# A change to a kernel

A Trainium2 kernel in Tile for eight cores. Each change is traced through the code before it is run; then its result is given, and at the end why.

## The inputs

From the reference program:

~~~python
kernel_name = 'mk_adj_resnorm_d4_adj_r2_b09a2d'
~~~

The reference program's inputs, by name, type and shape, before any split over the cores:

~~~text
x: bfloat16 [1354, 128]
adj: bfloat16 [1354, 1354]
L0_gnn_Wq: bfloat16 [1024, 128]
L0_gnn_Wk: bfloat16 [1024, 128]
L0_gnn_Wv: bfloat16 [1024, 128]
L0_gnn_Wo: bfloat16 [128, 1024]
L1_gnn_W: bfloat16 [128, 128]
L1_gnn_b: bfloat16 [128]
L2_gnn_kernel: bfloat16 [128, 128]
L2_gnn_bias: bfloat16 [128]
L3_gnn_v_node_feats: bfloat16 [4096, 128]
L3_gnn_uv_W1: bfloat16 [128, 128]
L3_gnn_uv_b1: bfloat16 [128]
L3_gnn_uv_W2: bfloat16 [128, 128]
L3_gnn_uv_b2: bfloat16 [128]
L3_gnn_uv_W3: bfloat16 [128, 128]
L3_gnn_uv_b3: bfloat16 [128]
L3_gnn_vu_W1: bfloat16 [128, 128]
L3_gnn_vu_b1: bfloat16 [128]
L3_gnn_vu_W2: bfloat16 [128, 128]
L3_gnn_vu_b2: bfloat16 [128]
L3_gnn_vu_W3: bfloat16 [128, 128]
L3_gnn_vu_b3: bfloat16 [128]
~~~

## The kernel

This version passes the check below.

~~~python
from contextlib import ExitStack, nullcontext
import math
import numpy as np
import ml_dtypes
import concourse.bass as bass
from concourse import mybir
from concourse.kernels.custom_comms import mesh
BF = mybir.dt.bfloat16
F32 = mybir.dt.float32
ACT = mybir.ActivationFunctionType
ALU = mybir.AluOpType
N, D, H, C = 1354, 128, 16, 8
L = 170
MP = 124
T = 11
GROUPS = [list(range(8))]
LIMIT = 76.0
SCALE = 128 ** -0.5
def input_shard_spec():
    return {}
def _consts():
    cb = np.zeros((128, 320), np.float32)
    cb[:, :128] = np.eye(128)
    cb[:, 128:256] = 1.0 / 128
    for p in range(128):
        for t in range(T):
            cb[p, 256 + t] = 1.0 if 11 * p + t < N else 0.0
        for i in range(16):
            cb[p, 272 + i] = 0.0 if (i % 2 == 1 and p >= 84 and (i // 2) % 4 < 3) else 1.0
        for v in range(4):
            cb[p, 288 + v] = 1.0 if (p // 8) % 4 == v else 0.0
        for r in range(8):
            cb[p, 304 + 2 * r] = 1.0 if r % 4 > 0 else 0.0
            cb[p, 305 + 2 * r] = 1.0 if r % 4 < 3 else 0.0
    cf = np.eye(128, dtype=np.float32) - 1.0 / 128
    return cb.astype(ml_dtypes.bfloat16), cf
def kernel(tc, ins, outs):
    nc = tc.nc
    out = outs[0]
    x, adj = ins["x"], ins["adj"]
    pid = nc.sync.partition_id()
    off = nc.sync.snap((pid * 677) // 4)
    base = nc.sync.snap((pid % 4) * 32)
    base_s = nc.scalar.snap((nc.scalar.partition_id() % 4) * 32)
    pid_v = nc.vector.partition_id()
    cb_np, cf_np = _consts()
    cbd = nc.inline_tensor(cb_np, name="cb")
    cfd = nc.inline_tensor(cf_np, name="cf")
    NCH = L * 128
    YS = (NCH + 16) * 8
    ybuf = nc.dram_tensor("ybuf", [3 * YS], BF)
    obuf = nc.dram_tensor("obuf", [(96 + NCH + 128) * 8], BF)
    def dr(t, offset, ap):
        return bass.AP(t, offset, ap)
    def sub(ap, offset, dims):
        return bass.AP(ap.tensor, ap.offset + offset, [ap.ap[0]] + dims)
    with (
        tc.sbuf_pool(name="const", bufs=1) as cp,
        tc.sbuf_pool(name="big", bufs=1) as big,
        ExitStack() as pe_order,
    ):
        cb = cp.tile([128, 320], BF, name="cb")
        cf = cp.tile([128, 128], F32, name="cf")
        ident = cb[:, 0:128]
        onesm = cb[:, 128:256]
        x2 = cp.tile([85, 2, 128], BF, name="x2")
        ar = cp.tile([85, 2, 1364], BF, name="ar")
        xT = cp.tile([128, L], BF, name="xT")
        wq = [cp.tile([128, 8, 128], BF, name=f"w{i}") for i in range(3)]
        wo = cp.tile([128, 1024], BF, name="wo")
        adjm = cp.tile([85, 16, L], BF, name="adjm")
        cbf = cp.tile([128, 64], F32, name="cbf")
        woT = cp.tile([128, 8, 128], BF, name="woT")
        dum = cp.tile([128, 1], F32, name="dum")
        zpad = cp.tile([16, 64], BF, name="zpad")
        warm = cp.tile([128, 128], BF, name="warm")
        ET = big.tile([128, 8, T, L], BF, name="ET")
        kT = [big.tile([128, T, MP], BF, name=f"kT{v}") for v in range(4)]
        kU = big.tile([128, T, MP], BF, name="kU")
        qT = big.tile([128, T * MP], BF, name="qT")
        Vx = big.tile([128, H, T, 32], BF, name="Vx")
        nc.vector.memset(zpad[:], 0.0)
        nc.gpsimd.dma_start(out=wq[2][:], in_=ins["L0_gnn_Wv"][:, :].rearrange("(p b) k -> p b k", b=8))
        nc.scalar.dma_start(out=cb[:], in_=cbd[:, :])
        nc.sync.dma_start(out=x2[:], in_=x[bass.ds(off, L), :].rearrange("(p s) d -> p s d", s=2))
        nc.sync.dma_start(out=ar[:, :, :N], in_=adj[bass.ds(off, L), :].rearrange("(p s) m -> p s m", s=2))
        nc.scalar.dma_start(out=wq[1][:], in_=ins["L0_gnn_Wk"][:, :].rearrange("(p b) k -> p b k", b=8))
        nc.scalar.dma_start(out=wq[0][:], in_=ins["L0_gnn_Wq"][:, :].rearrange("(p b) k -> p b k", b=8))
        nc.vector.memset(warm[:], 0.0)
        nc.vector.memset(ar[:, :, N:], 0.0)
        nc.gpsimd.memset(Vx[:].rearrange("p h t c -> p (h t c)").bitcast(F32), 0.0)
        nc.vector.tensor_copy(cbf[:], cb[:, 256:320])
        pe_order.enter_context(tc.manual_schedule(engines={mybir.EngineType.PE}))
        with (
            tc.psum_pool(name="psS", bufs=2) as psS,
            tc.psum_pool(name="psA", bufs=2) as psA,
        ):
            with tc.sbuf_pool(name="pro", bufs=1) as pro:
                pw = psA.tile([128, 512], F32, name="A")
                for _ in range(36):
                    nc.tensor.matmul(pw[:, :128], warm[:], warm[:], start=True, stop=True)
                nc.gpsimd.dma_start(out=dr(ybuf, NCH * 8, [[YS, 3], [64, 2], [1, 64]]), in_=zpad[:6])
                wT = [pro.tile([128, 1024], BF, name=f"wT{i}") for i in range(3)]
                def wtrans(i):
                    for h_, pool, nm, cpy in ((0, psS, "S", nc.vector.tensor_copy), (1, psA, "A", nc.scalar.copy)):
                        pt = pool.tile([128, 4, 128], BF, name=nm)
                        for b in range(4):
                            nc.tensor.transpose(pt[:, b, :], wq[i][:, 4 * h_ + b, :], ident)
                        cpy(wT[i][:].rearrange("k (j b) -> k b j", b=8)[:, 4 * h_:4 * h_ + 4], pt[:])
                def proj(i, q):
                    Y = (big if i == 2 else pro).tile([85, 2, 1024], BF, name=f"Y{i}")
                    for s_ in range(2):
                        for hlf in range(2):
                            ps = psA.tile([128, 512], F32, name="A")
                            nc.tensor.matmul(ps[:85, :], xT[:, 85 * s_:85 * s_ + 85], wT[i][:, 512 * hlf:512 * hlf + 512], start=True, stop=True)
                            (nc.scalar.copy if hlf else nc.vector.tensor_copy)(Y[:, s_, 512 * hlf:512 * hlf + 512], ps[:85, :])
                    q.dma_start(out=dr(ybuf, i * YS, [[1024, 85], [85 * 1024, 2], [1, 1024]]), in_=Y[:])
                def chunks(i, q, b_):
                    c_ = big.tile([MP, H, 88], BF, name=f"cc{i}")
                    q.dma_start(out=c_[:], in_=dr(ybuf, b_ * 8 + i * YS, [[88, MP], [N * 8, H], [1, 88]]))
                    return c_
                pt = psA.tile([128, 2, 128], BF, name="A")
                for s_ in range(2):
                    nc.tensor.transpose(pt[:, s_, :85], x2[:, s_, :], ident[:85, :85])
                nc.vector.tensor_copy(xT[:].rearrange("k (p s) -> k s p", s=2), pt[:, :, :85])
                wtrans(1)
                wtrans(0)
                proj(1, nc.sync)
                proj(0, nc.sync)
                kc = chunks(1, nc.sync, base)
                qc = chunks(0, nc.sync, base)
                wtrans(2)
                proj(2, nc.sync)
                vc = chunks(2, nc.sync, base)
                def flip(c_, dst):
                    c2 = pro.tile([MP, T, H, 8], BF, name="c2", bufs=2)
                    cv = c_[:].rearrange("p h (t c) -> p t h c", c=8)
                    for t0, nt, cpy in ((0, 6, nc.vector.tensor_copy), (6, 5, nc.scalar.copy)):
                        nc.vector.tensor_copy(c2[:, t0:t0 + nt], cv[:, t0:t0 + nt])
                        p_ = psA.tile([128, 6, 128], BF, name="A")
                        for j in range(nt):
                            nc.tensor.transpose(p_[:, j, :MP], c2[:, t0 + j].rearrange("p h c -> p (h c)"), ident[:MP, :MP])
                        cpy(dst[:, t0:t0 + nt], p_[:, :nt, :MP])
                Em = big.tile([128, T, L], BF, name="Em")
                def expo(t0, nt):
                    pt = psS.tile([128, 12, 2, 128], BF, name="S")
                    for t in range(t0, t0 + nt):
                        for s_ in range(2):
                            nc.tensor.transpose(pt[:MP, t, s_, :85], ar[:, s_, t::T][:, :MP], ident[:85, :85])
                    nc.scalar.activation(
                        Em[:MP, t0:t0 + nt, :].rearrange("p t (l s) -> p t l s", s=2),
                        pt[:MP, t0:t0 + nt, :, :85].rearrange("p t s l -> p t l s"), ACT.Exp, scale=2.0)
                expo(0, 6)
                flip(kc, kU)
                expo(6, 5)
                nc.vector.tensor_scalar(kT[0][:], kU[:], cbf[:, 32:33], None, ALU.mult)
                flip(qc, qT[:].rearrange("c (p t) -> c t p", t=T))
                lock = pro.tile([1, 8], BF, name="lock")
                landed = nc.gpsimd.tensor_copy(lock[:], qc[0:1, 0, 0:8])
                issue_q = tc.issue_after(landed.ins)
                with issue_q:
                  mesh.tile_mesh_allgather_device(
                      tc, ET[:MP].rearrange("p r t l -> p r (t l)"), Em[:MP].rearrange("p t l -> p (t l)"),
                      "R p f -> S p R f", replica_groups=GROUPS)
                for v in range(1, 4):
                    nc.vector.tensor_scalar(kT[v][:], kU[:], cbf[:, 32 + v:33 + v], None, ALU.mult)
                for g in range(4):
                    nc.vector.tensor_tensor(
                        Vx[:MP, g::4, :, 0:8],
                        vc[:, g::4, :].rearrange("p h (t c) -> p h t c", c=8),
                        cbf[:MP, :T].unsqueeze(1).unsqueeze(3).to_broadcast([MP, 4, T, 8]), ALU.mult)
                    nc.vector.tensor_copy(
                        Vx[:MP, g::4, :, 8], cbf[:MP, :T].unsqueeze(1).to_broadcast([MP, 4, T]))
            stat = big.tile([128, 4], BF, name="stat")
            safe = big.tile([1, 1], mybir.dt.int32, name="safe")
            gp = big
            Wall = cp.tile([128, 8, 128], BF, name="Wall")
            brow = cp.tile([1, 8, 128], BF, name="brow")
            onesr = cp.tile([1, L], BF, name="onesr")
            gate = kT[3][:, 0, 0:8]
            nc.gpsimd.tensor_copy(Wall[:, :, 0], gate)
            nc.gpsimd.tensor_copy(brow[:, :, 0], gate[0:1, :])
            nc.gpsimd.tensor_copy(wo[:, 0:8], gate)
            nc.gpsimd.tensor_copy(cf[:, 0:8], gate)
            nc.gpsimd.memset(onesr[:], 1.0)
            nc.sync.dma_start(out=wo[:], in_=ins["L0_gnn_Wo"][:, :])
            nc.sync.dma_start(out=cf[:], in_=cfd[:, :])
            wnames = ["L1_gnn_W", "L2_gnn_kernel"] + [f"L3_gnn_{d}_W{i}" for d in ("uv", "vu") for i in (1, 2, 3)]
            bnames = ["L1_gnn_b", "L2_gnn_bias"] + [f"L3_gnn_{d}_b{i}" for d in ("uv", "vu") for i in (1, 2, 3)]
            W = {}
            for i, nm in enumerate(wnames):
                W[nm] = Wall[:, i, :]
                nc.sync.dma_start(out=Wall[:, i, :], in_=ins[nm][:, :])
            for i, nm in enumerate(bnames):
                nc.sync.dma_start(out=brow[:, i, :], in_=ins[nm][:].unsqueeze(0))
            nc.sync.dma_start(out=dr(obuf, 0, [[48, 16], [1, 48]]), in_=zpad[:, :48])
            nc.sync.dma_start(out=dr(obuf, (96 + H * N) * 8, [[64, 16], [1, 64]]), in_=zpad[:, :64])
            epsc = cp.tile([128, 1], F32, name="epsc")
            halfW = cp.tile([128, 128], BF, name="halfW")
            nc.gpsimd.memset(epsc[:], 1e-5)
            nc.gpsimd.tensor_scalar(halfW[:], W["L1_gnn_W"], 0.5, None, ALU.mult)
            with tc.sbuf_pool(name="att", bufs=4) as att, nullcontext():
                pend = []
                step = [0]
                bg = []
                bg_ok = [0]
                def prep_w():
                    hold = []
                    for b0 in range(0, 8, 2):
                        def tr(b0=b0):
                            if not hold:
                                hold.append(psA.tile([128, 8, 128], BF, name="A"))
                            for b in (b0, b0 + 1):
                                nc.tensor.transpose(hold[0][:, b, :], wo[:, 128 * b:128 * b + 128], ident)
                            if b0 == 6:
                                nc.vector.tensor_copy(woT[:], hold[0][:])
                        bg.append(tr)
                def prep_adj(i0):
                    hold = []
                    for i in range(i0, i0 + 4):
                        def tr(i=i):
                            if not hold:
                                hold.append(psA.tile([85, 4, 2, 128], BF, name="A"))
                            pt = hold[0]
                            o = (677 * (i // 2)) // 4 + 85 * (i % 2)
                            for s_ in range(2):
                                nc.tensor.transpose(pt[:, i - i0, s_, :85], ar[:, s_, o:o + 85], ident[:85, :85])
                            if i == i0 + 3:
                                nc.vector.tensor_tensor(
                                    adjm[:, i0:i0 + 4, :].rearrange("p t (l s) -> p t s l", s=2), pt[:, :, :, :85],
                                    cbf[:85, 16 + i0:20 + i0].unsqueeze(2).unsqueeze(3).to_broadcast([85, 4, 2, 85]), ALU.mult)
                        bg.append(tr)
                def later(d, f):
                    pend.append((step[0] + d, f))
                def tick():
                    step[0] += 1
                    due = [e for e in pend if e[0] <= step[0]]
                    pend[:] = [e for e in pend if e[0] > step[0]]
                    for _, f in due:
                        f()
                    bg_ok[0] += 1
                    if bg and 15 <= bg_ok[0] <= 40 and step[0] > 45:
                        bg.pop(0)()
                def stats(after):
                    nc.gpsimd.memset(stat[:], 0.0)
                    for j, c_ in ((0, qc), (1, kc)):
                        n2 = big.tile([MP, H * T, 8], BF, name="n2")
                        nc.gpsimd.tensor_copy(n2[0:80, 0:8, 0], after[:, 0, 0, :])
                        cv = c_[:].rearrange("p h (t c) -> p (h t) c", c=8)
                        nc.gpsimd.tensor_tensor(n2[:], cv, cv, ALU.mult)
                        for w_ in (4, 2, 1):
                            nc.gpsimd.tensor_tensor(n2[:, :, :w_], n2[:, :, :w_], n2[:, :, w_:2 * w_], ALU.add)
                        nc.vector.reduce_max(stat[:MP, j:j + 1], n2[:, :, 0], mybir.AxisListType.X)
                    amx = big.tile([85, 4], F32, name="amx")
                    nc.vector.tensor_copy(amx[0:80, 0:4], after[:, 0, 0, 0:4])
                    for j in range(4):
                        nc.vector.tensor_reduce(
                            amx[:, j:j + 1], ar[:, j // 2, 682 * (j % 2):682 * (j % 2) + 682], mybir.AxisListType.X, ALU.max,
                            apply_absolute_value=True)
                    nc.vector.reduce_max(stat[:85, 2:3], amx[:], mybir.AxisListType.X)
                    stg = big.tile([128, 8, 4], BF, name="stg")
                    mesh.tile_mesh_allgather_device(tc, stg[:], stat[:], "R p f -> S p R f", replica_groups=GROUPS)
                    stm = big.tile([128, 4], BF, name="stm")
                    nc.vector.reduce_max(stm[:], stg[:].rearrange("p r j -> p j r"), mybir.AxisListType.X)
                    later(40, lambda: bound(stm))
                def bound(stm):
                    ps = psA.tile([1, 3, 128], F32, name="A")
                    for j in range(3):
                        nc.tensor.matmul(ps[:, j, :], stm[:, j:j + 1], ident, start=True, stop=True)
                    b_ = gp.tile([1, 8], F32, name="b_")
                    nc.vector.reduce_max(b_[:, 0:3], ps[:], mybir.AxisListType.X)
                    nc.vector.tensor_tensor(b_[:, 3:4], b_[:, 0:1], b_[:, 1:2], ALU.mult)
                    nc.vector.tensor_scalar(b_[:, 4:5], b_[:, 2:3], -2.0, LIMIT, ALU.mult, ALU.add)
                    nc.vector.tensor_tensor(b_[:, 5:6], b_[:, 4:5], b_[:, 4:5], ALU.mult)
                    nc.vector.scalar_tensor_tensor(b_[:, 6:7], b_[:, 3:4], SCALE * SCALE, b_[:, 5:6], ALU.mult, ALU.is_le)
                    nc.vector.tensor_scalar(b_[:, 4:5], b_[:, 4:5], 0.0, None, ALU.is_ge)
                    nc.vector.tensor_tensor(safe[:], b_[:, 6:7], b_[:, 4:5], ALU.mult)
                prep_w()
                for i0 in range(0, 16, 4):
                    prep_adj(i0)
                for g in range(4):
                    if g == 1:
                        later(20, lambda Og=Og: stats(Og))
                    bg_ok[0] = 0
                    OT = att.tile([128, 1360], BF, name="OT", bufs=2)
                    nc.gpsimd.memset(OT[:, N:], 1.0)
                    for R0, Rs, nR in ((0, 1, 3), (4, 1, 3), (3, 4, 2)):
                        w = L * nR
                        rsl = slice(R0, R0 + Rs * (nR - 1) + 1, Rs)
                        rstep = 169 if Rs == 1 else 677
                        accs = []
                        units = [(t, hh) for t in range(T) for hh in range(4)]
                        for c0 in range(0, 44, 3):
                            us = units[c0:c0 + 3]
                            nu = len(us)
                            S = psS.tile([128, 3, 512], F32, name="S")
                            for j, (t, hh) in enumerate(us):
                                qq = qT[32 * hh:32 * hh + 32, :]
                                nc.tensor.matmul(
                                    S[:MP, j, :w], kT[g][32 * hh:32 * hh + 32, t, :],
                                    sub(qq, (677 * R0) // 4, [[rstep, nR], [1, L]]), start=True, stop=True)
                            P = att.tile([MP, 3, w], BF, name="P", bufs=12)
                            P2 = att.tile([MP, 3, w], BF, name="P2", bufs=7)
                            nc.scalar.activation(P[:, :nu, :], S[:MP, :nu, :w], ACT.Exp, scale=SCALE)
                            for jj, (t, hh) in enumerate(us):
                                nc.vector.tensor_tensor(
                                    P2[:, jj, :].rearrange("p (r l) -> p r l", l=L),
                                    P[:, jj, :].rearrange("p (r l) -> p r l", l=L),
                                    ET[:MP, rsl, t, :], ALU.mult)
                            def pv(us=us, P2=P2, accs=accs, w=w, g=g):
                                if not accs:
                                    accs.append(psA.tile([128, 512], F32, name="A"))
                                acc = accs[0]
                                for j, (t, hh) in enumerate(us):
                                    nc.tensor.matmul(
                                        acc[32 * hh:32 * hh + 32, :w], Vx[:MP, 4 * hh + g, t, :], P2[:, j, :],
                                        start=(t == 0), stop=(t == T - 1))
                            n_ = step[0]
                            later(max(4, math.ceil(7.5 + 0.76 * n_) - n_), pv)
                            tick()
                        def ev(accs=accs, OT=OT, w=w, R0=R0, nR=nR, Rs=Rs):
                            acc = accs[0]
                            lw = 169 if Rs == 1 else L
                            nc.vector.tensor_copy(
                                sub(OT[:], (677 * R0) // 4, [[169 if Rs == 1 else 677, nR], [1, lw]]),
                                acc[:, :w].rearrange("c (r l) -> c r l", l=L)[:, :, :lw])
                        later(3 if step[0] > 20 else 7, ev)
                    Og = att.tile([80, 4, 17, 8], BF, name="Og", bufs=2)
                    rec = att.tile([80, 17, 4], F32, name="rec", bufs=2)
                    for k_, (t0, nt) in enumerate(((0, 6), (6, 6), (12, 5))):
                        hold = []
                        for j0 in range(0, nt, 2):
                            def flipO(OT=OT, t0=t0, js=range(j0, min(j0 + 2, nt)), hold=hold):
                                if not hold:
                                    hold.append(psA.tile([80, 6, 4, 32], BF, name="A"))
                                for j in js:
                                    nc.tensor.transpose(
                                        hold[0][:, j].rearrange("p a b -> p (a b)"),
                                        OT[:].rearrange("c (p t) -> c t p", t=17)[:, t0 + j, :], ident)
                            later(4 + (k_ * 3 + j0 // 2) * (g < 3), flipO)
                        def fin(t0=t0, nt=nt, Og=Og, rec=rec, g=g, hold=hold):
                            pm = hold[0]
                            nc.vector.reciprocal(rec[:, t0:t0 + nt, :], pm[:, :nt, :, 8])
                            nc.vector.tensor_tensor(
                                Og[:, :, t0:t0 + nt, :].rearrange("p h t c -> p t h c"), pm[:, :nt, :, 0:8],
                                rec[:, t0:t0 + nt, :].unsqueeze(3).to_broadcast([80, nt, 4, 8]), ALU.mult)
                        later(4 + (k_ * 3 + 2) * (g < 3), fin)
                    def st_(g=g, Og=Og):
                        for q, p0, np_, nt in ((0, 0, 40, 17), (1, 40, 39, 17), (0, 79, 1, 11)):
                            (nc.sync, nc.scalar if g == 3 else nc.sync)[q].dma_start(
                                out=dr(obuf, (96 + g * N + 17 * p0) * 8, [[136, np_], [4 * N * 8, 4], [1, 8 * nt]]),
                                in_=Og[p0:p0 + np_, :, 0:nt].rearrange("p h t c -> p h (t c)"))
                    later(14 if g < 3 else 5, st_)
                for _ in range(12):
                    tick()
        ok = nc.values_load(safe[0:1, 0:1], min_val=0, max_val=1, skip_runtime_bounds_check_because="a product of two comparison results, 0 or 1")
        with tc.If(ok == 0):
            with (
                tc.sbuf_pool(name="slow", bufs=1) as sl,
                tc.psum_pool(name="slp", bufs=1) as sp,
                tc.For_i(0, H, 1) as h,
            ):
                hT = []
                for c_ in (kc, qc):
                    p_ = sp.tile([8, 12, 128], BF, name="f")
                    for t in range(T):
                        nc.tensor.transpose(p_[:, t, :MP], c_[:, bass.ds(h, 1), 8 * t:8 * t + 8].rearrange("p o c -> p (o c)"), ident[:MP, :MP])
                    d_ = sl.tile([8, T * MP], BF, name=f"h{len(hT)}")
                    nc.vector.tensor_copy(d_[:].rearrange("c (p t) -> c t p", t=T), p_[:, :T, :MP])
                    hT.append(d_)
                vh = sl.tile([MP, T, 32], BF, name="vh")
                nc.vector.tensor_copy(vh[:], Vx[:MP, bass.ds(h, 1), :, :].rearrange("p o t c -> p (o t) c"))
                with tc.For_i(0, T, 1) as i:
                    ad = sl.tile([MP, T * MP], BF, name="ad")
                    nc.vector.memset(ad[:, N:], -1e30)
                    nc.sync.dma_start(out=ad[:, :N], in_=adj[bass.ds(i * 123, MP), :])
                    nc.vector.tensor_scalar(ad[:], ad[:], 2.0, None, ALU.mult)
                    qn = sl.tile([8, MP], BF, name="qn")
                    nc.vector.tensor_copy(qn[:], hT[1][:, bass.ds(i * 123, MP)])
                    S = sp.tile([128, 3, 512], F32, name="S")
                    kv = hT[0][:].rearrange("c (p t) -> c t p", t=T)
                    E = sl.tile([MP, T, MP], F32, name="E")
                    for b in range(3):
                        nt = min(4, T - 4 * b)
                        o_ = S[:MP, b, :MP * nt].rearrange("n (t p) -> n t p", p=MP)
                        nc.tensor.matmul(o_, qn[:], kv[:, 4 * b:4 * b + nt, :], start=True, stop=True)
                        nc.vector.scalar_tensor_tensor(
                            E[:, 4 * b:4 * b + nt, :], o_, SCALE,
                            ad[:].rearrange("n (p t) -> n t p", t=T)[:, 4 * b:4 * b + nt, :], ALU.mult, ALU.add)
                    mx = sl.tile([MP, 1], F32, name="mx")
                    nc.vector.tensor_reduce(mx[:], E[:], mybir.AxisListType.XY, ALU.max, negate=True)
                    Pb = sl.tile([MP, T, MP], BF, name="Pb")
                    nc.scalar.activation(Pb[:], E[:], ACT.Exp, bias=mx[:])
                    p_ = sp.tile([128, 12, 128], BF, name="t")
                    for t in range(T):
                        nc.tensor.transpose(p_[:MP, t, :MP], Pb[:, t, :], ident[:MP, :MP])
                    PT = sl.tile([MP, T, MP], BF, name="PT")
                    nc.vector.tensor_copy(PT[:], p_[:MP, :T, :MP])
                    O = sp.tile([128, 32], F32, name="O")
                    for t in range(T):
                        nc.tensor.matmul(O[:MP], PT[:, t, :], vh[:, t, :], start=(t == 0), stop=(t == T - 1))
                    nc.vector.reciprocal(mx[:], O[:MP, 8:9])
                    ob = sl.tile([MP, 8], BF, name="ob")
                    nc.vector.tensor_scalar(ob[:], O[:MP, 0:8], mx[:], None, ALU.mult)
                    nc.sync.dma_start(out=obuf[bass.ds((i * 123 + h * N + 96) * 8, MP * 8)].rearrange("(p c) -> p c", c=8), in_=ob[:])
        with (
            tc.sbuf_pool(name="tail", bufs=2) as tl,
            tc.psum_pool(name="psN", bufs=1) as psN,
            tc.psum_pool(name="psT", bufs=3) as psT,
        ):
            def dmy(n):
                pw = psN.tile([128, 128], F32, name="D")
                for _ in range(n):
                    nc.tensor.matmul(pw[:], warm[:], warm[:], start=True, stop=True)
            nc.scalar.activation(dum[:], epsc[:], ACT.Sqrt)
            Or0 = tl.tile([128, 1024], BF, name="Or0")
            Or1 = tl.tile([42, 1024], BF, name="Or1")
            nc.sync.dma_start(out=Or0[:], in_=dr(obuf, 768 - base * 8, [[1024, 128], [1, 1024]]))
            nc.scalar.dma_start(out=Or1[:], in_=dr(obuf, 768 - base_s * 8 + 128 * 1024, [[1024, 42], [1, 1024]]))
            OTr = tl.tile([128, 8, L], BF, name="OTr")
            dmy(44)
            for q_ in range(2):
                pt = psN.tile([128, 4, 256], BF, name=f"N{q_}")
                for j in range(4):
                    jb = 4 * q_ + j
                    nc.tensor.transpose(pt[:, j, 0:128], Or0[:, 128 * jb:128 * jb + 128], ident)
                    nc.tensor.transpose(pt[:, j, 128:170], Or1[:, 128 * jb:128 * jb + 128], ident[:42, :42])
                (nc.scalar.copy if q_ else nc.vector.tensor_copy)(OTr[:, 4 * q_:4 * q_ + 4], pt[:, :, :L])
            py = psT.tile([128, 176], F32, name="T")
            for jb in range(8):
                nc.tensor.matmul(py[:, :L], woT[:, jb, :], OTr[:, jb, :], start=(jb == 0), stop=(jb == 7))
            edge = tl.tile([128, 2], BF, name="edge", bufs=1)
            edges = tl.tile([128, 8, 2], BF, name="edges", bufs=1)
            nc.vector.tensor_copy(edge[:], py[:, 0:L:L - 1])
            mesh.tile_mesh_allgather_device(tc, edges[:], edge[:], "R p f -> S p R f", replica_groups=GROUPS)
            zt = tl.tile([128, L], F32, name="zt")
            nc.vector.tensor_tensor(zt[:], py[:, :L], xT[:], ALU.add)
            emask = tl.tile([128, 2], F32, name="emask", bufs=1)
            nc.vector.tensor_copy(emask[:], cbf[:, bass.ds(48 + 2 * pid_v, 2)])
            prv = edges[:].rearrange("p r f -> p (r f)")[:, bass.ds(nc.vector.snap(((pid_v + 7) % 8) * 2 + 1), 1)]
            nxt = edges[:].rearrange("p r f -> p (r f)")[:, bass.ds(nc.vector.snap(((pid_v + 1) % 8) * 2), 1)]
            nc.vector.scalar_tensor_tensor(zt[:, 0:1], prv, emask[:, 0:1], zt[:, 0:1], ALU.mult, ALU.add)
            nc.vector.scalar_tensor_tensor(zt[:, L - 1:L], nxt, emask[:, 1:2], zt[:, L - 1:L], ALU.mult, ALU.add)
            def nat(rhs, *aT):
                pn = [psN.tile([85, 128], F32, name=f"N{s_}") for s_ in range(2)]
                for s_ in range(2):
                    for i, a in enumerate(aT):
                        nc.tensor.matmul(pn[s_][:], a[:, 85 * s_:85 * s_ + 85], rhs,
                                         start=(i == 0), stop=(i == len(aT) - 1))
                return pn
            def gather(send):
                X = tl.tile([85, 8, 2, 128], BF, name="X")
                mesh.tile_mesh_allgather_device(
                    tc, X[:].rearrange("p r s d -> p r (s d)"), send[:].rearrange("p s d -> p (s d)"),
                    "R p f -> S p R f", replica_groups=GROUPS)
                dmy(20)
                return X
            def evac_send(pn):
                send = tl.tile([85, 2, 128], BF, name="send")
                nc.scalar.copy(send[:, 0], pn[0][:])
                nc.vector.tensor_copy(send[:, 1], pn[1][:])
                return send
            def biased(j):
                ps = psT.tile([128, 176], F32, name="T")
                nc.tensor.matmul(ps[:, :L], brow[:, j, :], onesr[:], start=True, stop=False)
                return ps
            def adjmm(X, ps):
                for i in range(16):
                    nc.tensor.matmul(ps[:, :L], X[:, i // 2, i % 2, :], adjm[:, i, :], start=False, stop=(i == 15))
                return ps
            def lin(ps, Wt, *rhs):
                for i, a in enumerate(rhs):
                    nc.tensor.matmul(ps[:, :L], Wt, a[:, :L], start=False, stop=(i == len(rhs) - 1))
                return ps
            def silu2(ps):
                th = tl.tile([128, L], F32, name="th")
                u = tl.tile([128, L], F32, name="u")
                nc.scalar.activation(th[:], ps[:, :L], ACT.Tanh, scale=0.5)
                nc.vector.tensor_copy(u[:], ps[:, :L])
                return th, u
            def leaky(ps):
                r_ = tl.tile([128, L], BF, name="lr")
                l_ = tl.tile([128, L], BF, name="ll")
                nc.scalar.activation(r_[:], ps[:, :L], ACT.Relu, scale=0.99)
                nc.vector.tensor_scalar(l_[:], ps[:, :L], 0.01, None, ALU.mult)
                return r_, l_
            def ln_send(zt, rhs, last=False):
                pc = psT.tile([128, 176], F32, name="T")
                nc.tensor.matmul(pc[:, :L], cf[:], zt[:], start=True, stop=True)
                sq = tl.tile([128, L], BF, name="sq")
                zb = tl.tile([128, L], BF, name="zb")
                nc.scalar.activation(sq[:], pc[:, :L], ACT.Square)
                nc.vector.tensor_copy(zb[:], pc[:, :L])
                pvn = psN.tile([85, 2], F32, name="V")
                for s_ in range(2):
                    nc.tensor.matmul(pvn[:, s_:s_ + 1], sq[:, 85 * s_:85 * s_ + 85], onesm[:, 0:1], start=True, stop=True)
                pn = nat(rhs, zb)
                rs = tl.tile([85, 2], F32, name="rs")
                nc.scalar.activation(rs[:], pvn[:], ACT.Sqrt, bias=epsc[:85])
                nc.vector.reciprocal(rs[:], rs[:])
                send = tl.tile([85, 2, 128], BF, name="send")
                nc.scalar.activation(send[:, 0], pn[0][:], ACT.Copy, scale=rs[:, 0:1])
                nc.vector.tensor_scalar(send[:, 1], pn[1][:], rs[:, 1:2], None, ALU.mult)
                if last:
                    return gather(send), None
                pv_ = psT.tile([128, 176], F32, name="T")
                nc.tensor.matmul(pv_[:, :L], onesm[:], sq[:], start=True, stop=True)
                X = gather(send)
                rb = tl.tile([128, L], F32, name="rb")
                nc.scalar.activation(rb[:], pv_[:, :L], ACT.Sqrt, bias=epsc[:])
                rb2 = tl.tile([128, L], F32, name="rb2")
                nc.vector.reciprocal(rb2[:], rb[:])
                xr = tl.tile([128, L], F32, name="xres")
                nc.vector.tensor_tensor(xr[:], pc[:, :L], rb2[:], ALU.mult)
                return X, xr, rb
            X, xr, rb = ln_send(zt, W["L1_gnn_W"])
            nc.scalar.activation(dum[:], rb[:, 0:1], ACT.Tanh)
            th, u = silu2(adjmm(X, biased(0)))
            s = tl.tile([128, L], BF, name="s")
            nc.vector.scalar_tensor_tensor(s[:], th[:], 1.0, u[:], ALU.add, ALU.mult)
            X = gather(evac_send(nat(halfW[:], s)))
            th, u = silu2(adjmm(X, biased(0)))
            nc.scalar.activation(dum[:], th[:, 0:1], ACT.Sqrt, bias=epsc[:], scale=0.0)
            zt = tl.tile([128, L], F32, name="zt")
            nc.vector.scalar_tensor_tensor(zt[:], th[:], 1.0, u[:], ALU.add, ALU.mult)
            nc.vector.scalar_tensor_tensor(zt[:], zt[:], 0.5, xr[:], ALU.mult, ALU.add)
            X, xr, _ = ln_send(zt, W["L2_gnn_kernel"])
            ps = adjmm(X, biased(1))
            zt = tl.tile([128, L], F32, name="zt")
            nc.vector.scalar_tensor_tensor(zt[:], ps[:, :L], 0.0, xr[:], ALU.max, ALU.add)
            X, x3, _ = ln_send(zt, W["L3_gnn_uv_W1"])
            x3k = tl.tile([128, L], F32, name="x3k", bufs=1)
            nc.gpsimd.tensor_copy(x3k[:], x3[:])
            for rd in range(5):
                d, nd, bo = ("uv", "vu", 2) if rd % 2 == 0 else ("vu", "uv", 5)
                a = leaky(adjmm(X, biased(bo)))
                dmy(3)
                a = leaky(lin(biased(bo + 1), W[f"L3_gnn_{d}_W2"], *a))
                dmy(3)
                ps = lin(biased(bo + 2), W[f"L3_gnn_{d}_W3"], *a)
                if rd < 4:
                    a = leaky(ps)
                    dmy(3)
                    X = gather(evac_send(nat(W[f"L3_gnn_{nd}_W1"], *a)))
                else:
                    r_ = tl.tile([128, L], F32, name="th")
                    zt = tl.tile([128, L], F32, name="zt")
                    nc.scalar.activation(r_[:], ps[:, :L], ACT.Relu, scale=0.99)
                    nc.vector.scalar_tensor_tensor(zt[:], ps[:, :L], 0.01, x3k[:], ALU.mult, ALU.add)
                    nc.vector.tensor_tensor(zt[:], zt[:], r_[:], ALU.add)
            X, _ = ln_send(zt, ident, last=True)
            oap = out[:, :]
            for i, (s_, a_) in enumerate(((0, 0), (1, 0), (0, 1), (1, 1))):
                n_ = 85 - s_
                eng = (nc.sync, nc.scalar)[i % 2]
                eng.dma_start(
                    out=bass.AP(oap.tensor, oap.offset + (677 * a_ + 85 * s_) * 128, [[128, n_], [169 * 128, 4], [1, 128]]),
                    in_=X[:n_, 4 * a_:4 * a_ + 4, s_, :])
            for a_ in range(2):
                r0 = 677 * a_ + 676
                (nc.sync, nc.scalar)[a_].dma_start(out=out[r0:r0 + 1, :], in_=X[84:85, 4 * a_ + 3, 1, :])
~~~

## The check

Each version is built for the chip and then run in the instruction-level simulator with its race detector on. The run must end, and the outputs must be finite and agree with the reference within bounds. A version can fail by a data race, a semaphore race, a deadlock, NaN or inf, wrong values, a read of memory that it has not written, or a refusal by the build. The simulator fills memory that was never written with NaN and refuses most reads of bytes that still belong to an earlier tile. Tile gives a tile its slot at its first write; tiles of one tag take their slots in the order in which the code first writes them, while other ready work may be reordered; a deadlock over slots is found when the kernel is built. The race detector takes semaphore waits and drains, with what follows from them, as order. Queue order serves between TensorE's matmuls and transposes, except in the row-tile case below; on another engine it does not order a compute instruction's write after an earlier compute instruction's read, whatever the distance. It also counts as data races, when nothing orders them, two engines on one PSUM bank and 32-partition quadrant, reads included; two matmuls from different row tiles of one tiling mode into one bank and quadrant; and two Pool instructions in which different Q7 cores both read or both write the same 16 partitions, the cores being counted from each operand's start partition. A wait on an engine's compute instruction covers its earlier compute instructions. Most reads of SBUF or PSUM bytes last written under another tensor's name are refused, padding included.

## Change 1, to the kernel above

~~~diff
--- before.py
+++ after.py
@@ -14,7 +14,7 @@
 MP = 124
 T = 11
 GROUPS = [list(range(8))]
-LIMIT = 76.0
+LIMIT = 64.0
 SCALE = 128 ** -0.5
 def input_shard_spec():
     return {}
@@ -203,33 +203,33 @@
                 pend = []
                 step = [0]
                 bg = []
+                cur = [None]
                 bg_ok = [0]
                 def prep_w():
                     hold = []
-                    for b0 in range(0, 8, 2):
-                        def tr(b0=b0):
+                    for b in range(8):
+                        def tr(b=b):
                             if not hold:
                                 hold.append(psA.tile([128, 8, 128], BF, name="A"))
-                            for b in (b0, b0 + 1):
-                                nc.tensor.transpose(hold[0][:, b, :], wo[:, 128 * b:128 * b + 128], ident)
-                            if b0 == 6:
+                            nc.tensor.transpose(hold[0][:, b, :], wo[:, 128 * b:128 * b + 128], ident)
+                            if b == 7:
                                 nc.vector.tensor_copy(woT[:], hold[0][:])
                         bg.append(tr)
                 def prep_adj(i0):
                     hold = []
                     for i in range(i0, i0 + 4):
-                        def tr(i=i):
-                            if not hold:
-                                hold.append(psA.tile([85, 4, 2, 128], BF, name="A"))
-                            pt = hold[0]
-                            o = (677 * (i // 2)) // 4 + 85 * (i % 2)
-                            for s_ in range(2):
+                        for s_ in range(2):
+                            def tr(i=i, s_=s_):
+                                if not hold:
+                                    hold.append(psA.tile([85, 4, 2, 128], BF, name="A"))
+                                pt = hold[0]
+                                o = (677 * (i // 2)) // 4 + 85 * (i % 2)
                                 nc.tensor.transpose(pt[:, i - i0, s_, :85], ar[:, s_, o:o + 85], ident[:85, :85])
-                            if i == i0 + 3:
-                                nc.vector.tensor_tensor(
-                                    adjm[:, i0:i0 + 4, :].rearrange("p t (l s) -> p t s l", s=2), pt[:, :, :, :85],
-                                    cbf[:85, 16 + i0:20 + i0].unsqueeze(2).unsqueeze(3).to_broadcast([85, 4, 2, 85]), ALU.mult)
-                        bg.append(tr)
+                                if i == i0 + 3 and s_ == 1:
+                                    nc.vector.tensor_tensor(
+                                        adjm[:, i0:i0 + 4, :].rearrange("p t (l s) -> p t s l", s=2), pt[:, :, :, :85],
+                                        cbf[:85, 16 + i0:20 + i0].unsqueeze(2).unsqueeze(3).to_broadcast([85, 4, 2, 85]), ALU.mult)
+                            bg.append(tr)
                 def later(d, f):
                     pend.append((step[0] + d, f))
                 def tick():
@@ -239,7 +239,7 @@
                     for _, f in due:
                         f()
                     bg_ok[0] += 1
-                    if bg and 15 <= bg_ok[0] <= 40 and step[0] > 45:
+                    if bg and 22 <= bg_ok[0] <= 42 and step[0] > 45:
                         bg.pop(0)()
                 def stats(after):
                     nc.gpsimd.memset(stat[:], 0.0)
@@ -252,18 +252,22 @@
                             nc.gpsimd.tensor_tensor(n2[:, :, :w_], n2[:, :, :w_], n2[:, :, w_:2 * w_], ALU.add)
                         nc.vector.reduce_max(stat[:MP, j:j + 1], n2[:, :, 0], mybir.AxisListType.X)
                     amx = big.tile([85, 4], F32, name="amx")
-                    nc.vector.tensor_copy(amx[0:80, 0:4], after[:, 0, 0, 0:4])
-                    for j in range(4):
+                    def part(j):
+                        nc.vector.tensor_copy(amx[:, j:j + 1], cur[0][0:85, 0, 0:1])
                         nc.vector.tensor_reduce(
                             amx[:, j:j + 1], ar[:, j // 2, 682 * (j % 2):682 * (j % 2) + 682], mybir.AxisListType.X, ALU.max,
                             apply_absolute_value=True)
-                    nc.vector.reduce_max(stat[:85, 2:3], amx[:], mybir.AxisListType.X)
-                    stg = big.tile([128, 8, 4], BF, name="stg")
-                    mesh.tile_mesh_allgather_device(tc, stg[:], stat[:], "R p f -> S p R f", replica_groups=GROUPS)
+                    def share():
+                        nc.vector.reduce_max(stat[:85, 2:3], amx[:], mybir.AxisListType.X)
+                        stg = big.tile([128, 8, 4], BF, name="stg")
+                        mesh.tile_mesh_allgather_device(tc, stg[:], stat[:], "R p f -> S p R f", replica_groups=GROUPS)
+                        later(20, lambda: bound(stg))
+                    for j in range(4):
+                        later(3 * j + 3, lambda j=j: part(j))
+                    later(16, share)
+                def bound(stg):
                     stm = big.tile([128, 4], BF, name="stm")
                     nc.vector.reduce_max(stm[:], stg[:].rearrange("p r j -> p j r"), mybir.AxisListType.X)
-                    later(40, lambda: bound(stm))
-                def bound(stm):
                     ps = psA.tile([1, 3, 128], F32, name="A")
                     for j in range(3):
                         nc.tensor.matmul(ps[:, j, :], stm[:, j:j + 1], ident, start=True, stop=True)
@@ -301,6 +305,7 @@
                                     sub(qq, (677 * R0) // 4, [[rstep, nR], [1, L]]), start=True, stop=True)
                             P = att.tile([MP, 3, w], BF, name="P", bufs=12)
                             P2 = att.tile([MP, 3, w], BF, name="P2", bufs=7)
+                            cur[0] = P2
                             nc.scalar.activation(P[:, :nu, :], S[:MP, :nu, :w], ACT.Exp, scale=SCALE)
                             for jj, (t, hh) in enumerate(us):
                                 nc.vector.tensor_tensor(
@@ -329,28 +334,28 @@
                     rec = att.tile([80, 17, 4], F32, name="rec", bufs=2)
                     for k_, (t0, nt) in enumerate(((0, 6), (6, 6), (12, 5))):
                         hold = []
-                        for j0 in range(0, nt, 2):
-                            def flipO(OT=OT, t0=t0, js=range(j0, min(j0 + 2, nt)), hold=hold):
+                        for j0 in range(nt):
+                            def flipO(OT=OT, t0=t0, js=(j0,), hold=hold):
                                 if not hold:
                                     hold.append(psA.tile([80, 6, 4, 32], BF, name="A"))
                                 for j in js:
                                     nc.tensor.transpose(
                                         hold[0][:, j].rearrange("p a b -> p (a b)"),
                                         OT[:].rearrange("c (p t) -> c t p", t=17)[:, t0 + j, :], ident)
-                            later(4 + (k_ * 3 + j0 // 2) * (g < 3), flipO)
+                            later(4 + (t0 + j0) * (g < 3), flipO)
                         def fin(t0=t0, nt=nt, Og=Og, rec=rec, g=g, hold=hold):
                             pm = hold[0]
                             nc.vector.reciprocal(rec[:, t0:t0 + nt, :], pm[:, :nt, :, 8])
                             nc.vector.tensor_tensor(
                                 Og[:, :, t0:t0 + nt, :].rearrange("p h t c -> p t h c"), pm[:, :nt, :, 0:8],
                                 rec[:, t0:t0 + nt, :].unsqueeze(3).to_broadcast([80, nt, 4, 8]), ALU.mult)
-                        later(4 + (k_ * 3 + 2) * (g < 3), fin)
+                        later(4 + (t0 + nt - 1) * (g < 3), fin)
                     def st_(g=g, Og=Og):
                         for q, p0, np_, nt in ((0, 0, 40, 17), (1, 40, 39, 17), (0, 79, 1, 11)):
                             (nc.sync, nc.scalar if g == 3 else nc.sync)[q].dma_start(
                                 out=dr(obuf, (96 + g * N + 17 * p0) * 8, [[136, np_], [4 * N * 8, 4], [1, 8 * nt]]),
                                 in_=Og[p0:p0 + np_, :, 0:nt].rearrange("p h t c -> p h (t c)"))
-                    later(14 if g < 3 else 5, st_)
+                    later(22 if g < 3 else 5, st_)
                 for _ in range(12):
                     tick()
         ok = nc.values_load(safe[0:1, 0:1], min_val=0, max_val=1, skip_runtime_bounds_check_because="a product of two comparison results, 0 or 1")
@@ -406,10 +411,10 @@
         with (
             tc.sbuf_pool(name="tail", bufs=2) as tl,
             tc.psum_pool(name="psN", bufs=1) as psN,
-            tc.psum_pool(name="psT", bufs=3) as psT,
+            tc.psum_pool(name="psT", bufs=2) as psT,
         ):
             def dmy(n):
-                pw = psN.tile([128, 128], F32, name="D")
+                pw = psN.tile([128, 128], F32, name="V")
                 for _ in range(n):
                     nc.tensor.matmul(pw[:], warm[:], warm[:], start=True, stop=True)
             nc.scalar.activation(dum[:], epsc[:], ACT.Sqrt)
@@ -448,50 +453,53 @@
                         nc.tensor.matmul(pn[s_][:], a[:, 85 * s_:85 * s_ + 85], rhs,
                                          start=(i == 0), stop=(i == len(aT) - 1))
                 return pn
-            def gather(send):
+            def gather(send, j=None):
+                ps = None if j is None else biased(j)
                 X = tl.tile([85, 8, 2, 128], BF, name="X")
                 mesh.tile_mesh_allgather_device(
                     tc, X[:].rearrange("p r s d -> p r (s d)"), send[:].rearrange("p s d -> p (s d)"),
                     "R p f -> S p R f", replica_groups=GROUPS)
-                dmy(20)
-                return X
+                dmy(28)
+                return X, ps
             def evac_send(pn):
                 send = tl.tile([85, 2, 128], BF, name="send")
                 nc.scalar.copy(send[:, 0], pn[0][:])
                 nc.vector.tensor_copy(send[:, 1], pn[1][:])
                 return send
-            def biased(j):
-                ps = psT.tile([128, 176], F32, name="T")
+            def biased(j, name="T"):
+                ps = psT.tile([128, 176], F32, name=name)
                 nc.tensor.matmul(ps[:, :L], brow[:, j, :], onesr[:], start=True, stop=False)
                 return ps
-            def adjmm(X, ps):
+            def adjmm(X, j):
+                X, ps = X
                 for i in range(16):
                     nc.tensor.matmul(ps[:, :L], X[:, i // 2, i % 2, :], adjm[:, i, :], start=False, stop=(i == 15))
                 return ps
-            def lin(ps, Wt, *rhs):
+            def lin(pss, Wt, *rhs):
                 for i, a in enumerate(rhs):
-                    nc.tensor.matmul(ps[:, :L], Wt, a[:, :L], start=False, stop=(i == len(rhs) - 1))
-                return ps
+                    for ps in pss:
+                        nc.tensor.matmul(ps[:, :L], Wt, a[:, :L], start=False, stop=(i == len(rhs) - 1))
+                return pss
             def silu2(ps):
                 th = tl.tile([128, L], F32, name="th")
                 u = tl.tile([128, L], F32, name="u")
                 nc.scalar.activation(th[:], ps[:, :L], ACT.Tanh, scale=0.5)
                 nc.vector.tensor_copy(u[:], ps[:, :L])
                 return th, u
-            def leaky(ps):
+            def leaky(ps, ps2):
                 r_ = tl.tile([128, L], BF, name="lr")
                 l_ = tl.tile([128, L], BF, name="ll")
                 nc.scalar.activation(r_[:], ps[:, :L], ACT.Relu, scale=0.99)
-                nc.vector.tensor_scalar(l_[:], ps[:, :L], 0.01, None, ALU.mult)
+                nc.vector.tensor_scalar(l_[:], ps2[:, :L], 0.01, None, ALU.mult)
                 return r_, l_
-            def ln_send(zt, rhs, last=False):
+            def ln_send(zt, rhs, j=None, last=False):
                 pc = psT.tile([128, 176], F32, name="T")
                 nc.tensor.matmul(pc[:, :L], cf[:], zt[:], start=True, stop=True)
                 sq = tl.tile([128, L], BF, name="sq")
                 zb = tl.tile([128, L], BF, name="zb")
                 nc.scalar.activation(sq[:], pc[:, :L], ACT.Square)
                 nc.vector.tensor_copy(zb[:], pc[:, :L])
-                pvn = psN.tile([85, 2], F32, name="V")
+                pvn = psN.tile([85, 2], F32, name="N2")
                 for s_ in range(2):
                     nc.tensor.matmul(pvn[:, s_:s_ + 1], sq[:, 85 * s_:85 * s_ + 85], onesm[:, 0:1], start=True, stop=True)
                 pn = nat(rhs, zb)
@@ -502,10 +510,10 @@
                 nc.scalar.activation(send[:, 0], pn[0][:], ACT.Copy, scale=rs[:, 0:1])
                 nc.vector.tensor_scalar(send[:, 1], pn[1][:], rs[:, 1:2], None, ALU.mult)
                 if last:
-                    return gather(send), None
+                    return gather(send)[0], None
                 pv_ = psT.tile([128, 176], F32, name="T")
                 nc.tensor.matmul(pv_[:, :L], onesm[:], sq[:], start=True, stop=True)
-                X = gather(send)
+                X = gather(send, j)
                 rb = tl.tile([128, L], F32, name="rb")
                 nc.scalar.activation(rb[:], pv_[:, :L], ACT.Sqrt, bias=epsc[:])
                 rb2 = tl.tile([128, L], F32, name="rb2")
@@ -513,40 +521,43 @@
                 xr = tl.tile([128, L], F32, name="xres")
                 nc.vector.tensor_tensor(xr[:], pc[:, :L], rb2[:], ALU.mult)
                 return X, xr, rb
-            X, xr, rb = ln_send(zt, W["L1_gnn_W"])
+            X, xr, rb = ln_send(zt, W["L1_gnn_W"], 0)
             nc.scalar.activation(dum[:], rb[:, 0:1], ACT.Tanh)
-            th, u = silu2(adjmm(X, biased(0)))
+            th, u = silu2(adjmm(X, 0))
             s = tl.tile([128, L], BF, name="s")
             nc.vector.scalar_tensor_tensor(s[:], th[:], 1.0, u[:], ALU.add, ALU.mult)
-            X = gather(evac_send(nat(halfW[:], s)))
-            th, u = silu2(adjmm(X, biased(0)))
+            X = gather(evac_send(nat(halfW[:], s)), 0)
+            th, u = silu2(adjmm(X, 0))
             nc.scalar.activation(dum[:], th[:, 0:1], ACT.Sqrt, bias=epsc[:], scale=0.0)
             zt = tl.tile([128, L], F32, name="zt")
             nc.vector.scalar_tensor_tensor(zt[:], th[:], 1.0, u[:], ALU.add, ALU.mult)
             nc.vector.scalar_tensor_tensor(zt[:], zt[:], 0.5, xr[:], ALU.mult, ALU.add)
-            X, xr, _ = ln_send(zt, W["L2_gnn_kernel"])
-            ps = adjmm(X, biased(1))
+            X, xr, _ = ln_send(zt, W["L2_gnn_kernel"], 1)
+            ps = adjmm(X, 1)
             zt = tl.tile([128, L], F32, name="zt")
             nc.vector.scalar_tensor_tensor(zt[:], ps[:, :L], 0.0, xr[:], ALU.max, ALU.add)
-            X, x3, _ = ln_send(zt, W["L3_gnn_uv_W1"])
+            X, x3, _ = ln_send(zt, W["L3_gnn_uv_W1"], 2)
             x3k = tl.tile([128, L], F32, name="x3k", bufs=1)
             nc.gpsimd.tensor_copy(x3k[:], x3[:])
             for rd in range(5):
                 d, nd, bo = ("uv", "vu", 2) if rd % 2 == 0 else ("vu", "uv", 5)
-                a = leaky(adjmm(X, biased(bo)))
-                dmy(3)
-                a = leaky(lin(biased(bo + 1), W[f"L3_gnn_{d}_W2"], *a))
-                dmy(3)
-                ps = lin(biased(bo + 2), W[f"L3_gnn_{d}_W3"], *a)
+                ps = adjmm(X, bo)
+                nxt = [biased(bo + 1, "T"), biased(bo + 1, "U")]
+                dmy(4)
+                lin(nxt, W[f"L3_gnn_{d}_W2"], *leaky(ps, ps))
+                ps = nxt
+                nxt = [biased(bo + 2, "T"), biased(bo + 2, "U")]
+                dmy(4)
+                lin(nxt, W[f"L3_gnn_{d}_W3"], *leaky(*ps))
+                ps = nxt
                 if rd < 4:
-                    a = leaky(ps)
-                    dmy(3)
-                    X = gather(evac_send(nat(W[f"L3_gnn_{nd}_W1"], *a)))
+                    dmy(6)
+                    X = gather(evac_send(nat(W[f"L3_gnn_{nd}_W1"], *leaky(*ps))), 7 - bo)
                 else:
                     r_ = tl.tile([128, L], F32, name="th")
                     zt = tl.tile([128, L], F32, name="zt")
-                    nc.scalar.activation(r_[:], ps[:, :L], ACT.Relu, scale=0.99)
-                    nc.vector.scalar_tensor_tensor(zt[:], ps[:, :L], 0.01, x3k[:], ALU.mult, ALU.add)
+                    nc.scalar.activation(r_[:], ps[0][:, :L], ACT.Relu, scale=0.99)
+                    nc.vector.scalar_tensor_tensor(zt[:], ps[1][:, :L], 0.01, x3k[:], ALU.mult, ALU.add)
                     nc.vector.tensor_tensor(zt[:], zt[:], r_[:], ALU.add)
             X, _ = ln_send(zt, ident, last=True)
             oap = out[:, :]
~~~

### Trace

1. The diff, hunk by hunk.
 - `LIMIT` goes from 76.0 to 64.0: a threshold inside `bound`.
 - `cur = [None]` is added. `prep_w` becomes 8 background items and `prep_adj` becomes 8 items per call. Each group keeps one psA tile, tag "A".
 - The background window becomes `22 <= bg_ok[0] <= 42`.
 - `stats` is split into `part(j)` and `share`, and `bound` now takes `stg` and builds `stm`.
 - `cur[0] = P2` is set in every chunk.
 - `flipO` does one transpose per tick, `fin` moves later, and `st_` goes from 14 to 22.
 - Tail: psT bufs 3 to 2, dummy matmuls move to tag "V", `pvn` moves to "N2", and a new tag "U" appears.
 - `gather` issues the bias matmul early. `lin` writes two banks, and `leaky` reads two.

2. `LIMIT`. A smaller limit only makes `b_[:, 4:5]` and the comparison harder to meet, so `safe` may become 0 more often. The `tc.If(ok == 0)` path then computes the same heads. Which path the drawn inputs take is not visible. No fault follows from the constant alone.

3. Tag "A" capacity. `psS` has `bufs=2` and `S` is `[128, 3, 512]` F32, which is 3 banks, so 6 banks. `psA` has `bufs=2` and each "A" tile fits one bank, so 2 banks. That makes 8 banks of 2 KiB, the PSUM size the Trainium skill's PSUM page gives. "A" therefore has exactly two slots, shared by `acc`, the background holds, the flip holds and `bound`'s `ps`.

4. Lifetime of `acc`. A block starts at step B = 45g + 15r. For n ≥ 15 the delay is `max(4, ...)` = 4, so the first `pv` runs at B+4 and the last (n = B+14) at B+18. `ev` is queued at step B+15 with delay 3 and also runs at B+18, after that `pv` in list order. One slot is therefore held from B+4 to B+18. For B=75 that is 79 to 93; for B=90 it is 94 to 108.

5. Background count. Items: 8 + 4·8 = 40; previously 4 + 16 = 20, and the old window 15..40 gave 26 pops, enough to finish inside g=1. In the new version g=0 pops nothing, because `step[0] > 45` is false through step 45. In g=1, `bg_ok` equals step − 45, and 22..42 gives 21 pops at steps 67 to 87.
 - Pops 1–8 (67–74) finish `prep_w`.
 - Pops 9–16 (75–82) finish `prep_adj(0)`.
 - Pops 17–21 (83–87) do five of the eight items of `prep_adj(4)`.

 The remaining three wait until g=2, where `bg_ok` is 22 at step 112, so they run at 112, 113 and 114. Only the last one (`i == i0 + 3 and s_ == 1`) issues the `tensor_tensor` that reads the bank. Does this hold stay open over the group boundary? Yes: from step 83 to step 114.

6. What else opens between 83 and 114? After g=1, at step 90, `later(4 + (t0 + j0) * (g < 3), flipO)` puts flip hold 0 at steps 94 to 99, with `fin` at 4+5, step 99. Hold 1 runs 100 to 105 and hold 2 runs 106 to 110. At step 94 two entries are due: the first `flipO`, queued at step 90 before the g=2 loop, and then the first `pv` of B=90, queued afterwards.
 - The `flipO` takes the slot that `acc` of B=75 freed through `ev` at 93.
 - The `pv` then runs `accs.append(psA.tile([128, 512], F32, name="A"))`, a third live tile.
 - The two slots belong to the `prep_adj(4)` hold and flip hold 0.

7. Can either slot be released before that `pv` matmul? Flip hold 0 is released by `fin`, which needs the transposes of steps 95 to 99. The adjacency hold is released by the multiply that needs the transposes of steps 112 to 114. All of these are TensorE instructions later in the code than the `pv` of step 94. `pe_order.enter_context(tc.manual_schedule(engines={mybir.EngineType.PE}))` keeps TensorE in written order, so none of them may pass it. The matmul waits for a slot whose release waits for instructions behind the matmul. That is a cycle, with no dependence on timing.

8. A second place, `bound`. `stats` is queued at step 45 with delay 20, so it runs at 65. `share` runs at 81 and `bound` at 65+16+20 = 101. It opens `ps` on tag "A" while `acc` of B=90 (94–108) and flip hold 1 (100–105) are both open. `fin` for hold 1 needs transposes at 101 to 105, again behind `bound`'s matmuls. Previously `bound` ran at 105, and the flips, two transposes per tick, ended at 102. This is an independent second cycle, even without the adjacency hold.

9. `part(j)`. It reads `cur[0][0:85, 0, 0:1]`. `cur[0] = P2` precedes the multiplies, but `tick()` runs after them, so column 0 of the P2 tile is written. The copy is then overwritten by the reduction. Closed.

10. Flip and store. For g<3 the last `fin` is at 4+16 = 20 and `st_` at 22, so the store follows it in the code. For g=3 everything is at 4 and `st_` at 5. Closed.

11. Tail banks. psN has V, N0, N1, N2 at one buffer; psT has T and U at two: 4 + 4 = 8 banks. In `ln_send`, `pc` and `pv_` fill both T slots, and `biased(j)` waits for the first of them to come free: `pv_`, whose last reader is the activation that writes `rb`. That activation needs only `pv_`, whose matmul comes earlier on TensorE, so there is no cycle. In the loop `ps` and `nxt` alternate T slots, and `leaky` frees the older one before the next request. `7 - bo` gives 5 after 2 and 2 after 5, matching the next round. The two groups of `lin` lie in different banks, so neither `start` clears the other's bits.

12. Weighing. The tail holds up. The "A" tag receives a third live tile at step 94 and again at step 101, both certain because TensorE order is fixed. The step 94 cycle is met first. The forecast is a deadlock over PSUM slots, found when the kernel is built.

Verdict before the run: it deadlocks (chance of passing: 4 in 100).

### Result

The version deadlocked.

~~~text
concourse.bass_interp.DeadlockException: Deadlock detected!
Tile OT_2305 (needed by I-2306, InstMemset from kernel.py::290) is waiting for a slot of tag 'OT' (without tag= or offset=, a tile's tag is its name) of pool 'att' (bufs=2); all of that tag's slots are held by OT_1652, OT_979.
Tile A_1705 (needed by I-1706, InstMatmult from kernel.py::320) is waiting for a slot of tag 'A' (without tag= or offset=, a tile's tag is its name) of pool 'psA' (bufs=2); all of that tag's slots are held by A_1555, A_1703.
If the tiles on a line above must be live at the same time, raise bufs= for their tag or give some of them another tag.
Core 0, ins I-1707, InstMatmult from kernel.py::320 deadlocked waiting for instruction I-1706, InstMatmult from kernel.py::320 to start in instruction I-1707
Core 0, ins I-1708, InstMatmult from kernel.py::320 deadlocked waiting for instruction I-1707, InstMatmult from kernel.py::320 to start in instruction I-1708
Core 0, ins I-1710, InstMatmult from kernel.py::303 deadlocked waiting for instruction I-1708, InstMatmult from kernel.py::320 to start in instruction I-1710
Core 0, ins I-1711, InstMatmult from kernel.py::303 deadlocked waiting for instruction I-1710, InstMatmult from kernel.py::303 to start in instruction I-1711
Core 0, ins I-1712, InstMatmult from kernel.py::303 deadlocked waiting for instruction I-1711, InstMatmult from kernel.py::303 to start in instruction I-1712
Core 0, ins I-1715, InstActivation from kernel.py::309 deadlocked waiting for instruction I-1710, InstMatmult from kernel.py::303 to complete in instruction I-1715
Core 0, ins I-1715, InstActivation from kernel.py::309 deadlocked waiting for instruction I-1712, InstMatmult from kernel.py::303 to complete in instruction I-1715
Core 0, ins I-1715, InstActivation from kernel.py::309 deadlocked waiting for instruction I-1711, InstMatmult from /
~~~

## Trying a fix

Steps 5 to 7 found it: A_1705, first written by I-1706 at line 320, is the accumulator of step 94; A_1555 is likely the adjacency hold and A_1703 flip hold 0. OT_2305 is a consequence, its holder OT_979 awaiting blocked flips. Step 8's `bound` needs moving too.

~~~diff
--- before.py
+++ after.py
@@ -240,5 +240,5 @@
                         f()
                     bg_ok[0] += 1
-                    if bg and 22 <= bg_ok[0] <= 42 and step[0] > 45:
+                    if bg and 22 <= bg_ok[0] <= 45 and step[0] > 45:
                         bg.pop(0)()
                 def stats(after):
@@ -262,5 +262,5 @@
                         stg = big.tile([128, 8, 4], BF, name="stg")
                         mesh.tile_mesh_allgather_device(tc, stg[:], stat[:], "R p f -> S p R f", replica_groups=GROUPS)
-                        later(20, lambda: bound(stg))
+                        later(30, lambda: bound(stg))
                     for j in range(4):
                         later(3 * j + 3, lambda j=j: part(j))
~~~

Window 22..45 gives 24 pops, three whole groups of eight, at steps 67 to 90, before the flips of 94. The last two groups run at 112 to 127. `bound` moves to 81+30 = 111, between the last `fin` at 110 and the first pop at 112. Beside the accumulator only one slot is then needed. The remaining risk is a tail fault that the build error hid; its slot chain recounts without a cycle. Chance of passing: 86 in 100.

The patched version passed the check.

The pass confirms both hunks together in the simulator; no run tested either alone, and the patched version was not run on a chip. The patch cures the fault for the check: it rearranges when the slots are asked for and keeps the finer split. It gives up the early `bound`, now at step 111 instead of 101 (105 in the starting kernel), and lets background transposes run through step 90.

## Why change 1 failed

A slot comes free only after every access to its tile, and `manual_schedule` keeps TensorE in written order, so a TensorE instruction must not be the first to write a tile of tag `A` while the release of both slots waits on TensorE instructions written after it. The rule comes from the code and the message. The starting kernel's 20 items fitted its 26 pops, so no background tile stayed open across a group, and its `bound` ran at step 105, after the flips.

On a chip. The build stops while the instructions are being ordered, so no program exists and nothing reaches a chip.

The trace in hindsight. Steps 5 to 7 decided it, and they hold. Step 8's second cycle recounts correctly, but it was not run on its own; the patched version lacks it, because `bound` runs after the last `fin` of the flips and before the next background pop. Steps 9 to 11 cover lines that the patched version keeps, and its pass settles those doubts for the simulator.

To carry over. When background work that shares PSUM slots is cut into smaller items, count the items each tile needs against the pops its window allows, and list every tile of the tag open at each step where the window or a group ends. Do the same for any deferred step, such as `bound`, that opens a tile of that tag.
